# A change to a kernel

A Trainium2 kernel in raw Bass. Each change is traced through the code before it is run; then its result is given, and at the end why.

## The inputs

From the reference program:

~~~python
kernel_name = 'mk_xattn_ffn_d2_seqx_r8_1cbab2'
~~~

The reference program's inputs, by name, type and shape:

~~~text
x: float32 [4, 256, 256]
ctx_1024: float32 [4, 256, 128]
mask_BxS2_bf1: bool [4, 256]
L0_xattn_Wq: float32 [256, 2048]
L0_xattn_Wk: float32 [128, 1024]
L0_xattn_Wv: float32 [128, 1024]
L0_xattn_Wo: float32 [2048, 256]
L0_ffn_Wr: float32 [256, 64]
L0_ffn_router_bias: float32 [64]
L0_ffn_Wg: float32 [64, 256, 64]
L0_ffn_Wu: float32 [64, 256, 64]
L0_ffn_Wd: float32 [64, 64, 256]
L0_ffn_Sg: float32 [2, 256, 256]
L0_ffn_Su: float32 [2, 256, 256]
L0_ffn_Sd: float32 [2, 256, 256]
L1_xattn_in_proj_w: float32 [256, 128]
L1_xattn_conv_w: float32 [256, 1, 4]
L1_xattn_conv_b: float32 [256]
L1_xattn_x_proj_w: float32 [40, 256]
L1_xattn_dt_proj_w: float32 [256, 8]
L1_xattn_dt_proj_b: float32 [256]
L1_xattn_A_log: float32 [256, 16]
L1_xattn_D: float32 [256]
L1_ffn_gate_w: float32 [32, 256]
L1_ffn_gate_up_proj: float32 [32, 192, 256]
L1_ffn_down_proj: float32 [32, 256, 96]
L1_ffn_shared_gate_w: float32 [512, 256]
L1_ffn_shared_up_w: float32 [512, 256]
L1_ffn_shared_down_w: float32 [256, 512]
L1_ffn_shared_expert_gate_w: float32 [1, 256]
~~~

## The kernel

This version passes the check below. Parts that the changes do not touch are left out, as marked.

~~~python
from contextlib import ExitStack
import concourse.bass as bass
from concourse import mybir
F32 = mybir.dt.float32
BF16 = mybir.dt.bfloat16
I32 = mybir.dt.int32
U32 = mybir.dt.uint32
U8 = mybir.dt.uint8
ALU = mybir.AluOpType
ACT = mybir.ActivationFunctionType
DVE_TILES = 6
AX = mybir.AxisListType.X
P = 128
BATCH = 4
SEQ = 256
TOKENS = BATCH * SEQ
D = 256
DC = D // P
TILES = TOKENS // P
# ... lines 20 to 25 left out
STATE = 16
RANK = 8
CONV = 4
INNER = 256
IC = INNER // P
PAD = 4
TOPK = 4
E0, H0, CAP = 64, 64, 64
# ... lines 34 to 40 stand in the diff
BLOCKS += -BLOCKS % 16
ROWS1 = BLOCKS * BLOCK
STEP = 2 * P
AHEAD = 8
STORES = 4
KT = TOPK * TILES
# ... lines 47 to 49 left out
NO_ROW = TOPK * TOKENS
FOLDS = 4
STATES_EACH = 5
UNITS_EACH = 2 * STATES_EACH
UNITS = {False: ((0,), (1,), (2,), (3, 4), (5,), (6,), (7,), (8, 9)),
         True: ((0,), (1, 2), (3,), (4, 5), (6,), (7, 8), (9,), (10, 11))}
BC_BUFS = 3
BC_BUF = (0, 1, 0, 1, 2, 0)
PREP_FOLD = 2 * PAIR * D + 2 * CTX
SMALL = CONV + 3 + STATE
ATTN_SCALE = float(CTX) ** -0.5
class Steps:
    def __init__(self, engine, semaphore):
        self.engine, self.semaphore, self.count = engine, semaphore, 0
# ... lines 64 to 67 left out
    def wait(self, instruction):
        self.engine.wait_ge(self.semaphore, self.mark(instruction))
    def settle(self):
        self.engine.wait_ge(self.semaphore, self.count)
def program(nc, t, out, stop=9):
    with ExitStack() as ctx:
        def sem(name):
            return ctx.enter_context(nc.semaphore(name))
        def sb(name, shape, dt=F32, stack=ctx):
            return stack.enter_context(nc.sbuf_tensor(name, shape, dt))
# ... lines 78 to 80 left out
        bc_dram = dram("bc_dram", (2 * STATE, TOKENS))
        tokens0_dram = dram("tokens0_dram", (TOKENS, D))
        results0_dram = dram("results0_dram", (TOPK * TOKENS, D))
        slots1_dram = dram("slots1_dram", (ROWS1, D))
        results1_dram = dram("results1_dram", (TOPK * TOKENS, D))
        xr = sb("xr", [P, TILES, D])
        xn = sb("xn", [P, TILES, D])
        xnT = sb("xnT", [P, DC, TOKENS])
        y_ssm = sb("y_ssm", [P, IC, TOKENS])
# ... lines 90 to 92 left out
        route1_w = sb("route1_w", [P, DC, E1 + 1])
# ... lines 94 to 96 left out
        zeros = sb("zeros", [P, D])
# ... lines 98 to 101 left out
        row_high = sb("row_high", [P, KT])
# ... lines 103 to 108 left out
        phase1 = ctx.enter_context(ExitStack())
        ctxT = sb("ctxT", [P, TOKENS], stack=phase1)
        ctxN = sb("ctxN", [P, TILES, CTX], stack=phase1)
        ctxN_cur = sb("ctxN_cur", [P, 2, CTX], stack=phase1)
        mask_u8 = sb("mask_u8", [P, BATCH, SEQ], U8, stack=phase1)
        mask_all = sb("mask_all", [P, BATCH, SEQ + 1], stack=phase1)
        mask_cur = sb("mask_cur", [P, SEQ + 1], stack=phase1)
        qk_w = sb("qk_w", [P, GROUPS, PAIR, DC, CTX], stack=phase1)
        vo_w = sb("vo_w", [P, GROUPS, PAIR, D], stack=phase1)
        in_w = sb("in_w", [P, INNER], stack=phase1)
        xproj_w = sb("xproj_w", [P, IC, 2 * STATE + RANK], stack=phase1)
        dtproj_w = sb("dtproj_w", [2 * STATE + RANK, INNER], stack=phase1)
        small_w = sb("small_w", [P, IC, SMALL], stack=phase1)
        a_neg = sb("a_neg", [P, IC, STATE], stack=phase1)
        xpad = sb("xpad", [P, IC, BATCH, PAD + SEQ], stack=phase1)
        u_in = sb("u_in", [P, IC, TOKENS], stack=phase1)
        dt_sb = sb("dt_sb", [P, IC, TOKENS], stack=phase1)
        du_sb = sb("du_sb", [P, IC, TOKENS], stack=phase1)
# ... lines 127 to 133 stand in the diff
        rowinv = sb("rowinv", [P, 2, 4], stack=phase1)
        with ExitStack() as before_mixer:
            fold_w = sb("fold_w", [P, FOLDS, PREP_FOLD], stack=before_mixer)
        b_bc = sb("b_bc", [P, BC_BUFS, TOKENS], stack=phase1)
        c_bc = sb("c_bc", [P, BC_BUFS, TOKENS], stack=phase1)
        qT = sb("qT", [P, 2, PAIR * SEQ], stack=phase1)
        probs = sb("probs", [P, 2, 4, SEQ], stack=phase1)
        probsT = sb("probsT", [P, 2, 2, PAIR * SEQ], stack=phase1)
        attT = sb("attT", [P, 2, PAIR * SEQ], stack=phase1)
        phase1.close()
        hshT = sb("hshT", [P, SC, TOKENS])
# ... lines 145 to 156 left out
        onehot = sb("onehot", [P, KT, E0])
        prod = sb("prod", [P, KT, E0])
        chosen = sb("chosen", [P, TILES * E0], BF16)
        cum = sb("cum", [P, TILES, E0])
        pos = sb("pos", [P, KT])
        over = sb("over", [P, KT])
        slot = sb("slot", [P, KT])
        slot_i = sb("slot_i", [P, KT], I32)
        part_i = sb("part_i", [P, 2, KT], I32)
        part_f = sb("part_f", [P, 2, KT])
        place_hot = sb("place_hot", [P, KT, P], BF16)
        block_hot = sb("block_hot", [P, KT, BLOCKS], BF16)
        block_rows = sb("block_rows", [P, KT, 2, BLOCKS], BF16)
# ... lines 170 to 172 left out
        counts = sb("counts", [P, E1])
        above = sb("above", [P, E1, TILES])
        nblk = sb("nblk", [P, E1])
        blk_end = sb("blk_end", [P, E1])
        first_slot = sb("first_slot", [P, E1])
        ones_row = sb("ones_row", [P, E1])
        behind = prod[0:1].rearrange("p a e -> p (a e)")[:, 0:BLOCKS * E1].rearrange("p (j e) -> p j e", e=E1)
        blk_ef = sb("blk_ef", [1, BLOCKS])
        blk_e = sb("blk_e", [1, BLOCKS], I32)
        sgate = sb("sgate", [P, TILES])
        xb = sb("xb", [P, AHEAD, 2, D])
        ew = sb("ew", [P, AHEAD, 1536])
        xbT = sb("xbT", [P, 2, DC, STEP])
        h_silu = sb("h_silu", [P, 2, 2, P])
        hT = sb("hT", [P, 2, 2, P])
        yb = sb("yb", [P, STORES, 2, D])
        yg = (hshT[:].rearrange("p j t -> p (j t)").rearrange("p (n k d) -> p n k d", n=4, k=TOPK),
              xb[:].rearrange("p n u d -> p (n u d)").rearrange("p (n k d) -> p n k d", n=4, k=TOPK))
# ... lines 191 to 210 left out
        decay_free, decay_set, drive_set, product_set, y_added = (
            sem(n) for n in ("decay_free", "decay_set", "drive_set", "product_set", "y_added"))
# ... lines 213 to 221 left out
        weights_loaded = [sem(f"weights_loaded_{k}") for k in range(AHEAD)]
        class Moe:
            def __init__(self, n, experts, rows, tokens, results):
                self.experts, self.blocks, self.steps = experts, rows // P, rows // STEP
                self.tokens, self.results = tokens, results
# ... lines 227 to 233 left out
                self.scattered = sem("scattered") if n == 1 else None
# ... lines 235 to 248 left out
                self.y_done = sem(f"y_done{n}")
                self.y_copied = sem(f"y_copied{n}")
                self.blocks_ready = sem("blocks_ready") if n == 1 else None
                self.tokens_loaded = (weights_loaded if n else [sem(f"tokens_loaded_{k}") for k in range(AHEAD)])
                self.early_h = EARLY_H[n]
                self.before = 0 if n == 0 else ROWS0 // STEP
                self.combined = sem(f"combined{n}")
                self.scaled = sem(f"results_scaled{n}")
                self.late_combined = sem(f"late_combined{n}")
        y_stored = [sem(f"y_stored_{k}") for k in range(STORES)]
        results_loaded = [sem(f"results_loaded_{a}") for a in range(TILES // 2)]
        moe0 = Moe(0, E0, ROWS0, tokens0_dram, results0_dram)
# ... lines 261 to 269 stand in the diff
            sp.dma_start(xr[:], dst_tokens(t["x"])).then_inc(ld_x, 16)
            sp.dma_start(ctxT[:], t["ctxT"]).then_inc(ld_ctx, 16)
            sp.dma_start(in_w[:], t["in_w"]).then_inc(ld_ssm, 16)
            sp.dma_start(small_w[:], t["small_w"]).then_inc(ld_ssm, 16)
            sp.dma_start(xproj_w[:], t["xproj_w"]).then_inc(ld_ssm, 16)
            sp.dma_start(dtproj_w[2 * STATE:, :], t["dtproj_w"]).then_inc(ld_ssm, 16)
            sp.dma_start(mask_u8[:].rearrange("p b s -> p (b s)"),
                         t["mask"].broadcast_to([P, TOKENS])).then_inc(ld_mask, 16)
            for g in range(FOLDS):
                sp.dma_start(fold_w[:, g, :], t["fold_w"][g]).then_inc(ld_fold[g], 16)
            with sp.Fori(0, GROUPS // FOLDS - 1) as m:
                for g in range(FOLDS):
                    sp.wait_ge(fold_done, FOLDS * m + (g + 1))
                    sp.dma_start(fold_w[:, g, :], t["fold_w"][bass.ds(FOLDS * m + (g + FOLDS), 1)]
                                 .rearrange("a p f -> (a p) f")).then_inc(ld_fold[g], 16)
            sp.dma_start(ctxN[:], dst_tokens(t["ctx"])).then_inc(ld_ctx, 16)
# ... lines 286 to 290 left out
            for r in range(0, TOPK * TOKENS, 2048):
                sp.dma_start(dst_tokens(results0_dram[r:r + 2048, :]),
                             zeros[:].unsqueeze(1).broadcast_to([P, 2048 // P, D])).then_inc(zero_filled, 16)
            sp.wait_ge(xdbl_copied, 2)
            sp.dma_start(bc_dram, xdbl[0:2 * STATE, :]).then_inc(bc_stored, 16)
            sp.wait_ge(bc_stored, 16)
            def spread(n, j):
                for row, dst in ((n, b_bc), (n + STATE, c_bc)):
                    sp.dma_start(dst[:, BC_BUF[j], :], bc_dram[bass.ds(row, 1), :].broadcast_to([P, TOKENS])
                                 ).then_inc(bc_loaded[BC_BUF[j]], 16)
            for j in (0, 1, 4):
                spread(j, j)
            for r in range(0, ROWS1, 2048):
                sp.dma_start(dst_tokens(slots1_dram[r:r + 2048, :]),
# ... lines 305 to 327 stand in the diff
                        sp.wait_ge(moe.y_done, s - (AHEAD - 1))
                        load_weights(s, k)
            def result_loads(moe):
                for k in range(STORES):
                    sp.wait_ge(y_stored[k], 32 * ((moe.before + moe.steps) // STORES))
                by_choice = moe.results.rearrange("(k a p) d -> p k a d", p=P, a=TILES)
                for a in (0, 1, 6, 7, 2, 3, 4, 5):
                    sp.dma_start(results(a), by_choice[:, :, a, :]).then_inc(results_loaded[a // 2], 16)
            def weights0(s, k):
# ... lines 337 to 351 stand in the diff
                sp.dma_start(shared_w[:], t["shared1_w"]).then_inc(ld_shared1, 16)
                result_loads(moe0)
            if stop >= 4:
                expert_loads(moe1, weights1, 3)
                result_loads(moe1)
            if stop >= 4:
                for a in range(0, TILES, 2):
                    if a < DVE_TILES:
                        sp.wait_ge(moe1.combined, a + 2)
                    else:
                        sp.wait_ge(moe1.late_combined, a + 2 - DVE_TILES)
                    sp.dma_start(dst_tokens(out)[:, a:a + 2, :], xr[:, a:a + 2, :]).then_inc(out_stored, 16)
                sp.wait_ge(out_stored, 16 * TILES // 2)
            else:
                if stop == 1:
                    sp.wait_ge(o_taken, BATCH + 1)
                elif stop == 3:
                    sp.wait_ge(z_added, BATCH)
                else:
                    sp.wait_ge(moe0.combined, DVE_TILES)
                    sp.wait_ge(moe0.late_combined, TILES - DVE_TILES)
                sp.dma_start(dst_tokens(out), xr[:]).then_inc(out_stored, 16)
                sp.wait_ge(out_stored, 16)
        @block.gpsimd
        def _(pool):
# ... lines 377 to 393 left out
            nc.gpsimd.iota(row_high[:], pattern=[[1, KT]], base=-KT, channel_multiplier=0,
# ... lines 395 to 405 left out
            def mixer_drive(b, u):
                j, c = u // 2, u % 2
                loads = (-32, -32, 0, 0, None, 32)[j]
                pool.wait_ge(bc_loaded[BC_BUF[j]], b * 32 if loads is None else b * 64 + loads)
                pool.wait_ge(decay_free, b * UNITS_EACH + (u + 1 - UNITS_EACH))
                nc.gpsimd.tensor_tensor(drive[:, c, :], du_sb[:, c, :], b_bc[:, BC_BUF[j], :], ALU.mult
                                        ).then_inc(drive_set, 1)
            def next_sequence(b):
                pool.wait_ge(inv_ready, 8 * b + 8)
                nc.gpsimd.tensor_copy(mask_cur[:], mask_flat[:, bass.ds((b + 1) * (SEQ + 1), SEQ + 1)]
                                      ).then_inc(mask_set, 1)
# ... lines 417 to 430 stand in the diff
                    nc.gpsimd.tensor_tensor(hshT[:, k // 2, k % 2 * 512:(k % 2 + 1) * 512], sh_silu[:, k % 2, :],
                                            sh_up[:, k % 2, :], ALU.mult).then_inc(moe.sh_h_ready, 1)
            def expert_tokens(moe):
                def load(s):
                    for u in range(2):
                        nc.gpsimd.indirect_dma_start(
                            out=xb[:, s % AHEAD, u, :], out_offset=None, in_=moe.tokens,
                            in_offset=bass.IndirectOffsetOnAxis(ap=row_get[:, 2 * s + u:2 * s + u + 1], axis=0),
                            bounds_check=TOKENS - 1, oob_is_err=False).then_inc(moe.tokens_loaded[s % AHEAD], 16)
                def store(s):
                    pool.wait_ge(moe.y_copied, s + 1)
                    for u in range(2):
                        nc.gpsimd.indirect_dma_start(
                            out=moe.results,
                            out_offset=bass.IndirectOffsetOnAxis(ap=row_put[:, 2 * s + u:2 * s + u + 1], axis=0),
                            in_=yb[:, s % STORES, u, :], in_offset=None,
                            bounds_check=TOPK * TOKENS - 1, oob_is_err=False).then_inc(y_stored[s % STORES], 16)
                if moe is moe0:
# ... lines 449 to 452 left out
                    pool.wait_ge(zero_filled, 16 * (TOPK * TOKENS // 2048))
# ... lines 454 to 459 left out
                else:
                    pool.wait_ge(moe.slots_ready, 1)
                    pool.wait_ge(slots_zeroed, 16 * (ROWS1 // 2048))
                    for k in range(TOPK):
                        for a in range(TILES):
                            c = k * TILES + a
                            nc.gpsimd.indirect_dma_start(
                                out=moe.tokens, out_offset=bass.IndirectOffsetOnAxis(ap=slot_i[:, c:c + 1], axis=0),
                                in_=xn[:, a, :], in_offset=None, bounds_check=ROWS1 - 1, oob_is_err=False,
                            ).then_inc(moe.scattered, 16)
# ... lines 470 to 472 left out
            def combine(moe):
                for k in range(TOPK):
                    for a in range(DVE_TILES, TILES):
                        pool.wait_ge(moe.scaled, k * (TILES - DVE_TILES) + a - DVE_TILES + 1)
                        ins = nc.gpsimd.tensor_tensor(xr[:, a, :], xr[:, a, :], results(a)[:, k, :], ALU.add)
# ... lines 478 to 483 left out
            if stop >= 2:
                shared_h(moe0)
                expert_tokens(moe0)
                combine(moe0)
            if stop >= 4:
                shared_h(moe1)
                expert_tokens(moe1)
                combine(moe1)
        @block.tensor
        def _(pe):
            pe.sem_inc(t_done, 1)
# ... lines 495 to 514 left out
            def fold(g):
                first = 4 + 2 * (g % 2)
# ... lines 517 to 532 left out
            def mixer_projection(k):
# ... lines 534 to 543 left out
                else:
# ... lines 545 to 549 left out
                    mm(bank[7][:], dtproj_w[2 * STATE:, c * P:(c + 1) * P],
                       xdbl[2 * STATE:, h * 512:(h + 1) * 512], start=True, stop=True).then_inc(dt_done, 1)
# ... lines 552 to 659 left out
            def shared_out(moe):
                pe.wait_ge(moe.sh_h_ready, moe.early_h)
                pe.wait_ge(moe.late_h_ready, 2 * SC - moe.early_h)
                for a in range(TILES):
                    for j in range(SC):
                        ins = mm(bank[4 + a // 2][:, a % 2 * D:(a % 2 + 1) * D], hshT[:, j, a * P:(a + 1) * P],
                                 shared_w[:, 2048 + j * D:2048 + (j + 1) * D], start=(j == 0), stop=(j == SC - 1))
                    if a % 2:
                        ins.then_inc(moe.sh_y_done, 1)
            def rows_of_slots(moe):
                pe.wait_ge(moe.places_ready, 3)
                n = moe.blocks
                for c in range(KT):
                    ins = mm(bank[3][:, 0:2 * n], place_hot[:, c, :], block_rows[:, c, :, 0:n],
                             start=(c == 0), stop=(c == KT - 1))
                ins.then_inc(moe.rows_done, 1)
            def experts(moe):
                hidden = P if moe is moe0 else H1
                weights_each = 16 if moe is moe0 else 80
                tokens_each = 32 if moe is moe0 else 80
                def turn(s, m, k, first):
                    pe.wait_ge(moe.tokens_loaded[k], tokens_each * m + (tokens_each + 16 * moe.before // AHEAD))
                    if not first:
                        pe.wait_ge(moe.xt_copied, s - 1)
                    for c in range(DC):
                        for u in range(2):
                            ins = nc.tensor.transpose(bank[k % 2][:, (c * 2 + u) * P:(c * 2 + u + 1) * P],
                                                      xb[:, k, u, c * P:(c + 1) * P], ident[:])
                    ins.then_inc(moe.xt_done, 1)
                def gate_up(s, m, k, first):
                    parity = k % 2
                    pe.wait_ge(weights_loaded[k], weights_each * m + (weights_each + 16 * moe.before // AHEAD))
                    pe.wait_ge(moe.xt_copied, s + 1)
                    if not first:
                        pe.wait_ge(moe.h_ready, s - 1)
                    for u in range(2):
                        for w in range(2):
                            for c in range(DC):
                                o = ((u * 2 + w) * DC + c) * hidden
                                ins = mm(bank[2 + parity][0:hidden, (w * 2 + u) * P:(w * 2 + u + 1) * P],
                                         ew[:, k, o:o + hidden], xbT[:, parity, c, u * P:(u + 1) * P],
                                         start=(c == 0), stop=(c == DC - 1))
                    ins.then_inc(moe.gu_done, 1)
                def down(s, k, first):
                    parity = k % 2
                    pe.wait_ge(moe.h_ready, s + 1)
                    if not first:
                        pe.wait_ge(moe.y_copied, s - 1)
                    o = 4 * DC * hidden
                    for u in range(2):
                        ins = mm(bank[4 + parity][:, u * D:(u + 1) * D], hT[0:hidden, parity, u, :],
                                 ew[0:hidden, k, o + u * D:o + (u + 1) * D], start=True, stop=True)
                    ins.then_inc(moe.y_done, 1)
                def steps(m, first, last):
                    for k in range(AHEAD):
                        s = m * AHEAD + k
                        if not (last and k == AHEAD - 1):
                            turn(s + 1, m + (k + 1) // AHEAD, (k + 1) % AHEAD, first and k == 0)
                        gate_up(s, m, k, first and k < 2)
                        if not (first and k == 0):
                            down(s - 1, (k - 1) % AHEAD, first and k < 3)
# ... lines 721 to 729 left out
            def feed_forward(moe, n):
                turn_norm(n)
                route(moe, 4 * min(n, 2))
                if moe is moe1:
                    pe.wait_ge(ld_shared1, 16)
                else:
                    pe.wait_ge(ld_shared, 16)
                for k in range(2 * SC):
# ... lines 738 to 745 stand in the diff
                experts(moe)
            if stop >= 2:
                feed_forward(moe0, 1)
            if stop >= 3:
                for b in range(BATCH):
                    pe.wait_ge(z_gated, b + 1)
                    for lc in range(2):
                        for c in range(IC):
                            ins = nc.tensor.transpose(bank[b][:, lc * D + c * P:lc * D + (c + 1) * P],
                                                      xn[:, 2 * b + c, lc * P:(lc + 1) * P], ident[:])
                    ins.then_inc(zT_done, 1)
            if stop >= 4:
                feed_forward(moe1, 3)
        @block.scalar
        def _(act):
            steps = Steps(act, act_step)
            act.sem_inc(pt_copied, 1)
            act.sem_inc(u_copied, 1)
# ... lines 764 to 783 left out
            def copy_fold(g):
                first = 4 + 2 * (g % 2)
                act.wait_ge(fold_done, g + 1)
                run(qk_flat[:, g * 512:(g + 1) * 512], bank[first][:], ACT.Copy)
                run(vo_flat[:, g * 512:(g + 1) * 512], bank[first + 1][:], ACT.Copy).then_inc(fold_copied, 1)
# ... lines 789 to 793 left out
            def softplus_exp(c):
                act.wait_ge(sp_neg, c + 1)
                run(decay[:, c, :], decay[:, c, :], ACT.Exp).then_inc(sp_exp, 1)
# ... lines 797 to 811 left out
            def decays(b, u):
                j, c = u // 2, u % 2
                act.wait_ge(decay_free, b * UNITS_EACH + (u + 1 - UNITS_EACH))
                run(decay[:, c, :].rearrange("p (b l) -> p b l", b=BATCH)[:, :, 1:],
                    dt_sb[:, c, :].rearrange("p (b l) -> p b l", b=BATCH)[:, :, 1:], ACT.Exp,
                    scale=a_neg[:, c, bass.ds(b * STATES_EACH + (j - STATES_EACH), 1)]).then_inc(decay_set, 1)
            def attention(b, last, beside_mixer=False):
                for hp in range(GROUPS):
# ... lines 820 to 837 left out
                    if beside_mixer:
                        if hp in (3, 4):
                            softplus_exp(hp - 3)
                        if hp == 5:
                            act.wait_ge(sp_one, 1)
                            run(drive[:], du_sb[:], ACT.Ln).then_inc(sp_ln, 1)
# ... lines 844 to 865 left out
            with act.Fori(1, BATCH - 1) as b:
                attention(b, False)
            attention(BATCH - 1, True)
            def feed_forward(moe, n):
# ... lines 870 to 872 left out
                run(expl[:, :, 0:moe.experts], logits[:, :, 0:moe.experts], ACT.Exp)
                if moe is moe1:
                    run(sgate[:], sgate[:], ACT.Exp, scale=-1.0)
                run(top_e[:], top_v[:], ACT.Exp).then_inc(moe.exp_ready, 1)
                for k in range(2 * SC):
                    act.wait_ge(moe.sh_gu_done, k + 1)
                    if k >= 2:
                        if k - 2 < moe.early_h:
                            act.wait_ge(moe.sh_h_ready, k - 1)
                        else:
                            act.wait_ge(moe.late_h_ready, k - 1 - moe.early_h)
                    run(sh_up[:, k % 2, :], bank[6 + k % 2][:], ACT.Copy)
                    run(sh_silu[:, k % 2, :], bank[4 + k % 2][:], ACT.Silu).then_inc(moe.sh_silu_done, 1)
                hidden = P if moe is moe0 else H1
# ... lines 887 to 890 left out
                def silu(s, parity):
                    act.wait_ge(moe.gu_done, s + 1)
                    if moe is moe0:
                        for e in range(2):
                            r = slice(e * H0, (e + 1) * H0)
                            ins = run(h_silu[r, parity, :, r],
                                      bank[2 + parity][r, 0:2 * P].rearrange("p (u t) -> p u t", u=2)[:, :, r],
                                      ACT.Silu)
                    else:
# ... lines 900 to 922 stand in the diff
                        if k == 0:
                            act.wait_ge(results_loaded[a // 2], 64 if moe is moe1 else 32)
                        run(results(a)[:, k, :], results(a)[:, k, :], ACT.Copy, scale=wts[:, k, a:a + 1]
                            ).then_inc(moe.scaled, 1)
            if stop >= 2:
                feed_forward(moe0, 1)
            if stop >= 3:
                norm_std(2)
                for b in range(BATCH):
                    act.wait_ge(ln_out, TILES * 2 + 2 * b + 2)
                    run(xn[:, 2 * b:2 * b + 2, :], xn[:, 2 * b:2 * b + 2, :], ACT.Silu).then_inc(z_ready, 1)
            if stop >= 4:
                feed_forward(moe1, 3)
        @block.vector
# ... lines 937 to 943 stand in the diff
                    ins = v.bn_stats(stats[:, a, :], xr[:, a, :])
                    steps.mark(ins)
                steps.settle()
                for a in range(TILES):
# ... lines 948 to 953 left out
                for a in range(TILES):
                    v.tensor_scalar(xn[:, a, :], xr[:, a, :], moments[:, a, 0:1], rstd[:, a:a + 1],
                                    ALU.subtract, ALU.mult).then_inc(ln_out, 1)
# ... lines 957 to 969 left out
            u4 = u_in[:].rearrange("p c (b l) -> p c b l", b=BATCH)
            for k in range(CONV):
                for c in range(IC):
                    src = xpad[:, c, :, PAD - CONV + 1 + k:PAD - CONV + 1 + k + SEQ]
                    w = small_w[:, c, k:k + 1]
                    if k == 0:
                        ins = v.tensor_scalar(u4[:, c], src, w, None, ALU.mult)
                    else:
                        ins = v.scalar_tensor_tensor(u4[:, c], src, w, u4[:, c], ALU.mult, ALU.add)
# ... lines 979 to 985 left out
            steps.mark(v.tensor_scalar(mask_all[:, :, 0:SEQ], mask_u8[:], 1.0, -MASKED, ALU.subtract, ALU.mult))
            v.tensor_reduce(mask_all[:, :, SEQ], mask_u8[:], AX, ALU.max).then_inc(mask_set, 1)
            dve.wait_ge(a_exp, 1)
            v.tensor_scalar(a_neg[:], a_neg[:], -1.0, None, ALU.mult).then_inc(a_ready, 1)
            def copy_xdbl(h):
                dve.wait_ge(xdbl_done, h + 1)
                v.tensor_copy(xdbl[:, h * 512:(h + 1) * 512], bank[7][0:2 * STATE + RANK, :]).then_inc(xdbl_copied, 1)
            qk_flat = qk_w[:].rearrange("p g j c d -> p (g j c d)")
            vo_flat = vo_w[:].rearrange("p g j d -> p (g j d)")
            def copy_fold(g):
                first = 4 + 2 * (g % 2)
                dve.wait_ge(fold_done, g + 1)
                v.tensor_copy(qk_flat[:, g * 512:(g + 1) * 512], bank[first][:])
                v.tensor_copy(vo_flat[:, g * 512:(g + 1) * 512], bank[first + 1][:]).then_inc(late_fold_copied, 1)
            def softmax_max(i, hp):
                dve.wait_ge(s_done, i + 1)
                v.memset(pace[:], 0.0)
                for j in range(4):
                    ins = v.tensor_tensor_reduce(
                        out=probs[:, hp % 2, j, :], in0=bank[1 + j // 2][:, j % 2 * SEQ:(j % 2 + 1) * SEQ],
                        in1=mask_cur[:, 0:SEQ], scale=1.0, scalar=-3e38, op0=ALU.add, op1=ALU.max,
# ... lines 1007 to 1009 left out
                v.tensor_scalar(negmax[:, hp % 2, :], rowmax[:, hp % 2, :], -ATTN_SCALE, None, ALU.mult
                                ).then_inc(max_ready, 1)
            def softmax_inv(i, hp):
# ... lines 1013 to 1015 left out
                v.tensor_scalar(rowinv[:, hp % 2, :], rowinv[:, hp % 2, :], mask_cur[:, SEQ:SEQ + 1], None,
                                ALU.mult).then_inc(inv_ready, 1)
            def mixer_scan(b, u):
                j, c = u // 2, u % 2
                U = b * UNITS_EACH + (u - UNITS_EACH)
# ... lines 1021 to 1034 stand in the diff
                if hp == 5:
                    steps.settle()
                    dve.wait_ge(sp_one, 1)
                    steps.mark(v.scalar_tensor_tensor(decay[:], du_sb[:], 1.0, decay[:], ALU.subtract, ALU.subtract))
                if hp == 6:
                    dve.wait_ge(sp_ln, 1)
                    steps.settle()
                    steps.mark(v.tensor_tensor(decay[:], drive[:], decay[:], ALU.subtract))
            def mixer_end(hp):
                if hp == 0:
                    copy_xdbl(0)
                if hp == 1:
                    dve.wait_ge(u_ready, 2)
                    for c in range(IC):
                        steps.mark(v.tensor_scalar(y_ssm[:, c, :], u_in[:, c, :], small_w[:, c, CONV + 2:CONV + 3],
                                                   None, ALU.mult))
                if hp in (2, 3):
                    c = hp - 2
                    dve.wait_ge(dt_copied, 2 * c + 2)
                    v.scalar_tensor_tensor(decay[:, c, :], dt_sb[:, c, :], -1.0, dt_sb[:, c, :], ALU.mult, ALU.min
                                           ).then_inc(sp_neg, 1)
                if hp == 4:
                    dve.wait_ge(sp_exp, 2)
                    v.tensor_scalar(du_sb[:], decay[:], 1.0, None, ALU.add).then_inc(sp_one, 1)
                if hp == 6:
                    steps.settle()
                    steps.wait(v.scalar_tensor_tensor(dt_sb[:], dt_sb[:], 0.0, decay[:], ALU.max, ALU.add))
                    for n in range(2):
                        v.memset(decay[:, n, :].rearrange("p (b l) -> p b l", b=BATCH)[:, :, 0:1], 0.0
# ... lines 1064 to 1067 left out
                    v.tensor_tensor(du_sb[:], dt_sb[:], u_in[:], ALU.mult).then_inc(du_ready, 1)
            xr_flat = xr[:].rearrange("p a d -> p (a d)")
            def attention(b, last, beside_mixer=False):
                for hp in range(GROUPS):
                    i = b * GROUPS + hp
                    more = not (last and hp == GROUPS - 1)
                    units = () if beside_mixer else UNITS[last][hp]
# ... lines 1075 to 1079 left out
                    if beside_mixer:
                        mixer_middle(hp)
                    else:
                        mixer_scan(b, units[0])
                    if more:
# ... lines 1085 to 1095 stand in the diff
            dve.wait_ge(mask_set, 2)
            softmax_max(0, 0)
            copy_fold(FOLDS)
            copy_fold(FOLDS + 1)
            softmax_inv(0, 0)
# ... lines 1101 to 1103 left out
            with dve.Fori(1, BATCH - 1) as b:
                attention(b, False)
            attention(BATCH - 1, True)
            dve.wait_ge(o_taken, BATCH + 1)
            def feed_forward(moe, n):
                norm(n)
                E = moe.experts
                lg, ex = logits[:, :, 0:E], expl[:, :, 0:E]
# ... lines 1112 to 1117 stand in the diff
                else:
                    src = bank[0][:, 0:TILES * (E + 1)].rearrange("p (a e) -> p a e", e=E + 1)
                    steps.mark(v.tensor_copy(lg, src[:, :, 0:E]))
                    steps.wait(v.tensor_copy(sgate[:], src[:, :, E]))
                steps.wait(v.tensor_reduce(tmax[:], lg, AX, ALU.max))
# ... lines 1123 to 1134 left out
                steps.wait(v.tensor_tensor(hot.rearrange("p (a e) -> p a e", e=E),
                                           iota_e[:, 0:E].unsqueeze(1).broadcast_to([P, KT, E]),
                                           idxf[:].rearrange("p k a -> p (k a)").unsqueeze(2).broadcast_to([P, KT, E]),
                                           ALU.is_equal))
                with nc.allow_low_precision(reason="sums of zeros and a one are exact"):
                    v.tensor_reduce(chosen[:, 0:TILES * E], hot.rearrange("p (k m) -> p m k", k=TOPK), AX,
                                    ALU.add).then_inc(moe.chosen_ready, 1)
                dve.wait_ge(moe.cum_done, 1)
                cm = cum[:].rearrange("p a e -> p (a e)")[:, 0:TILES * E]
                if moe is moe0:
                    steps.wait(v.tensor_copy(cm, bank[1][:, 0:TILES * E]))
                else:
# ... lines 1147 to 1150 left out
                    steps.wait(v.tensor_reduce(nblk[:], above[:], AX, ALU.add))
                    steps.wait(v.tensor_tensor_scan(blk_end[:], ones_row[:], nblk[:], 0.0, ALU.mult, ALU.add))
                    steps.wait(v.tensor_tensor(first_slot[:], blk_end[:], nblk[:], ALU.subtract))
                    steps.wait(v.tensor_scalar(first_slot[:], first_slot[:], float(BLOCK), None, ALU.mult))
                    steps.wait(v.tensor_tensor(cm.rearrange("p (a e) -> p a e", e=E),
                                               bank[1][:, 0:TILES * E].rearrange("p (a e) -> p a e", e=E),
                                               first_slot[:].unsqueeze(1).broadcast_to([P, TILES, E]), ALU.add))
                steps.wait(v.tensor_tensor(prd.rearrange("p (k m) -> p k m", k=TOPK),
                                           hot.rearrange("p (k m) -> p k m", k=TOPK),
                                           cm.unsqueeze(1).broadcast_to([P, TOPK, TILES * E]), ALU.mult))
                steps.wait(v.tensor_reduce(pos[:], prd.rearrange("p (a e) -> p a e", e=E), AX, ALU.add))
                fidx = idxf[:].rearrange("p k a -> p (k a)")
                fw = wts[:].rearrange("p k a -> p (k a)")
                if moe is moe0:
                    steps.mark(v.tensor_scalar(over[:], pos[:], float(CAP), None, ALU.is_ge))
                    steps.wait(v.scalar_tensor_tensor(slot[:], fidx, float(CAP), pos[:], ALU.mult, ALU.add))
                    v.scalar_tensor_tensor(slot_i[:], over[:], SKIP, slot[:], ALU.mult, ALU.add
                                           ).then_inc(moe.slots_ready, 1)
                else:
                    v.tensor_copy(slot_i[:], pos[:]).then_inc(moe.slots_ready, 1)
                dve.wait_ge(moe.slots_ready, 1)
                def shared_h(first, last):
                    for k in range(first, last):
                        dve.wait_ge(moe.sh_silu_done, k + 1)
# ... lines 1175 to 1187 stand in the diff
                steps.wait(v.tensor_copy(part_f[:], part_i[:]))
                steps.mark(v.tensor_tensor(block_hot[:, :, 0:B], iota_j[:, 0:B].unsqueeze(1).broadcast_to([P, KT, B]),
                                           part_f[:, 0, :].unsqueeze(2).broadcast_to([P, KT, B]), ALU.is_equal))
                v.tensor_tensor(place_hot[:], iota_p[:].unsqueeze(1).broadcast_to([P, KT, P]),
                                part_f[:, 1, :].unsqueeze(2).broadcast_to([P, KT, P]), ALU.is_equal
                                ).then_inc(moe.places_ready, 1)
                steps.settle()
                v.tensor_tensor(block_rows[:, :, 0, 0:B], block_hot[:, :, 0:B],
                                row_high[:].unsqueeze(2).broadcast_to([P, KT, B]), ALU.mult
                                ).then_inc(moe.places_ready, 1)
                v.tensor_scalar(block_rows[:, :, 1, 0:B], block_hot[:, :, 0:B], row_low[:], None, ALU.mult
                                ).then_inc(moe.places_ready, 1)
                if moe is moe0:
                    shared_h(moe.early_h, 2 * SC)
                dve.wait_ge(moe.exp_ready, 1)
                steps.wait(v.tensor_reduce(zsum[:], ex, AX, ALU.add))
                steps.wait(v.reciprocal(zsum[:], zsum[:]))
                steps.wait(v.tensor_tensor(wts[:], top_e[:, :, 0:TOPK].rearrange("p a k -> p k a"),
                                           zsum[:].unsqueeze(1).broadcast_to([P, TOPK, TILES]), ALU.mult))
                steps.wait(v.tensor_reduce(psum4[:], wts[:].rearrange("p k a -> p a k"), AX, ALU.add))
                if moe is moe1:
                    steps.wait(v.tensor_scalar(psum4[:], psum4[:], 1e-20, None, ALU.add))
                steps.wait(v.reciprocal(psum4[:], psum4[:]))
                steps.wait(v.tensor_tensor(wts[:], wts[:], psum4[:].unsqueeze(1).broadcast_to([P, TOPK, TILES]), ALU.mult))
                dve.wait_ge(moe.rows_done, 1)
                steps.wait(v.tensor_scalar(row_f[:, 0:B], bank[3][:, 0:B], float(P), float(NO_ROW), ALU.mult, ALU.add))
                steps.wait(v.tensor_tensor(row_put[:, 0:B], bank[3][:, B:2 * B], row_f[:, 0:B], ALU.add))
                v.tensor_scalar(row_get[:, 0:B], row_put[:, 0:B], TOKENS - 1, None, ALU.bitwise_and
                                ).then_inc(moe.rows_ready, 1)
                if moe is moe1:
                    steps.wait(v.tensor_scalar(sgate[:], sgate[:], 1.0, None, ALU.add))
                    steps.wait(v.reciprocal(sgate[:], sgate[:]))
                for q in range(4):
                    dve.wait_ge(moe.sh_y_done, q + 1)
                    if moe is moe0:
                        v.tensor_tensor(xr[:, 2 * q:2 * q + 2, :], xr[:, 2 * q:2 * q + 2, :],
                                        bank[4 + q][:].rearrange("p (a d) -> p a d", a=2), ALU.add
                                        ).then_inc(moe.sh_y_added, 1)
                    else:
                        for a in range(2):
                            ins = v.scalar_tensor_tensor(xr[:, 2 * q + a, :], bank[4 + q][:, a * D:(a + 1) * D],
                                                         sgate[:, 2 * q + a:2 * q + a + 1], xr[:, 2 * q + a, :],
                                                         ALU.mult, ALU.add)
                        ins.then_inc(moe.sh_y_added, 1)
                dve.wait_ge(moe.sh_y_added, 4)
                hidden = P if moe is moe0 else H1
                if moe is moe0:
                    steps.wait(v.memset(hT[:], 0.0))
                def product(s, parity):
                    dve.wait_ge(moe.silu_done, s + 1)
                    up = bank[2 + parity][:, 2 * P:4 * P].rearrange("p (u t) -> p u t", u=2)
                    if moe is moe0:
                        for e in range(2):
                            r = slice(e * H0, (e + 1) * H0)
                            ins = v.tensor_tensor(hT[r, parity, :, r], h_silu[r, parity, :, r], up[r, :, r], ALU.mult)
                    else:
                        ins = v.tensor_tensor(hT[0:hidden, parity], h_silu[0:hidden, parity], up[0:hidden], ALU.mult)
                    ins.then_inc(moe.h_ready, 1)
                def copy_y(s, k, first):
                    parity = k % 2
                    dve.wait_ge(moe.y_done, s + 1)
                    if not first:
# ... lines 1250 to 1261 left out
                for first in range(0, DVE_TILES, 2):
                    for k in range(TOPK):
                        for a in (first, first + 1):
                            if k == 0:
                                dve.wait_ge(results_loaded[a // 2], 64 if moe is moe1 else 32)
# ... lines 1267 to 1278 left out
            if stop >= 3:
# ... lines 1280 to 1285 left out
                for b in range(BATCH):
                    dve.wait_ge(zT_done, b + 1)
                    v.tensor_tensor(xr[:, 2 * b:2 * b + 2, :], xr[:, 2 * b:2 * b + 2, :],
                                    bank[b][:].rearrange("p (a d) -> p a d", a=2), ALU.add).then_inc(z_added, 1)
                dve.wait_ge(z_added, BATCH)
# ... lines 1291 to 1349 left out
~~~

## The check

Each version is built for the chip and then run in the instruction-level simulator with its race detector on. The run must end, and the outputs must be finite and agree with the reference within bounds. A version can fail by a data race, a semaphore race, a deadlock, NaN or inf, wrong values, a read of memory that it has not written, or a refusal by the build. The simulator fills memory that was never written with NaN and refuses most reads of bytes that still belong to an earlier tile.

## Change 1, to the kernel above

~~~diff
--- before.py
+++ after.py
@@ -34,7 +34,7 @@
 E1, H1 = 32, 96
 SHARED = 512
 SC = SHARED // P
-EARLY_H = 5, 3
+EARLY_H = 5, 2
 ROWS0 = E0 * CAP
 BLOCK = 128
 BLOCKS = E1 + (TOKENS * TOPK - E1) // BLOCK
@@ -127,7 +127,7 @@
         xdbl = sb("xdbl", [2 * STATE + RANK, TOKENS], stack=phase1)
         decay = sb("decay", [P, 2, TOKENS], stack=phase1)
         drive = sb("drive", [P, 2, TOKENS], stack=phase1)
-        state = sb("state", [P, TOKENS], stack=phase1)
+        state = sb("state", [P, 2, TOKENS], stack=phase1)
         rowmax = sb("rowmax", [P, 2, 4], stack=phase1)
         negmax = sb("negmax", [P, 2, 4], stack=phase1)
         rowsum = sb("rowsum", [P, 2, 4], stack=phase1)
@@ -261,9 +261,14 @@
         moe1 = Moe(1, E1, ROWS1, slots1_dram, results1_dram)
         def dst_tokens(ap):
             return ap.rearrange("(a p) d -> p a d", p=P)
-        def load_tokens(engine, s, k):
-            engine.dma_start(xb[:, k], dst_tokens(moe1.tokens[bass.ds(s * STEP, STEP), :])
-                             ).then_inc(moe1.tokens_loaded[k], 16)
+        def load_block_weights(engine, s, k, j):
+            e = engine.value_load(blk_e[0:1, bass.ds(s * 2 + j, 1)], min_val=0, max_val=E1 - 1)
+            engine.dma_start(ew[:, k, j * 384:(j + 1) * 384],
+                             t["experts1_gu"][bass.ds(e, 1)].rearrange("a p f -> (a p) f")
+                             ).then_inc(weights_loaded[k], 16)
+            engine.dma_start(ew[0:H1, k, 768 + j * D:768 + (j + 1) * D],
+                             t["experts1_d"][bass.ds(e, 1)].rearrange("a p f -> (a p) f")
+                             ).then_inc(weights_loaded[k], 16)
         block = ctx.enter_context(nc.Block())
         @block.sync
         def _(sp):
@@ -305,23 +310,22 @@
                              zeros[:].unsqueeze(1).broadcast_to([P, 2048 // P, D])).then_inc(slots_zeroed, 16)
             with sp.Fori(0, BATCH - 2) as m:
                 for done, j, ahead in ((1, 2, 0), (2, 3, 0), (3, 0, 1), (4, 1, 1), (5, 4, 1)):
-                    sp.wait_ge(y_added, UNITS_EACH * m + (2 * done + 1))
+                    sp.wait_ge(y_added, UNITS_EACH * m + (2 * done + 2))
                     spread(STATES_EACH * m + (STATES_EACH * ahead + j), j)
             for done, j in ((1, 2), (2, 3), (3, 5)):
-                sp.wait_ge(y_added, UNITS_EACH * (BATCH - 2) + 2 * done + 1)
+                sp.wait_ge(y_added, UNITS_EACH * (BATCH - 2) + 2 * done + 2)
                 spread(STATES_EACH * (BATCH - 2) + j, j)
             def expert_loads(moe, load_weights, n):
                 if moe is moe0:
+                    sp.wait_ge(y_added, 2 * STATE + 2)
                     sp.wait_ge(ln_out, TILES * (n + 1))
                     sp.dma_start(dst_tokens(moe.tokens), xn[:]).then_inc(moe.tokens_stored, 16)
                 else:
                     sp.wait_ge(moe.blocks_ready, 1)
                 for k in range(AHEAD):
                     load_weights(k, k)
-                if moe is moe1:
-                    sp.wait_ge(moe.scattered, 16 * KT)
-                    for k in range(AHEAD):
-                        load_tokens(sp, k, k)
+                    if moe is moe1:
+                        load_block_weights(sp, k, k, 1)
                 with sp.Fori(1, moe.steps // AHEAD) as m:
                     for k in range(AHEAD):
                         s = m * AHEAD + k
@@ -337,15 +341,7 @@
                 sp.dma_start(ew[:, k, :], t["experts0_w"][bass.ds(s, 1)].rearrange("a p f -> (a p) f")
                              ).then_inc(weights_loaded[k], 16)
             def weights1(s, k):
-                experts = [sp.value_load(blk_e[0:1, bass.ds(s * 2 + j, 1)], min_val=0, max_val=E1 - 1)
-                           for j in range(2)]
-                for j, e in enumerate(experts):
-                    sp.dma_start(ew[:, k, j * 384:(j + 1) * 384],
-                                 t["experts1_gu"][bass.ds(e, 1)].rearrange("a p f -> (a p) f")
-                                 ).then_inc(weights_loaded[k], 16)
-                    sp.dma_start(ew[0:H1, k, 768 + j * D:768 + (j + 1) * D],
-                                 t["experts1_d"][bass.ds(e, 1)].rearrange("a p f -> (a p) f")
-                                 ).then_inc(weights_loaded[k], 16)
+                load_block_weights(sp, s, k, 0)
             if stop >= 2:
                 expert_loads(moe0, weights0, 1)
                 sp.wait_ge(moe0.sh_y_done, 4)
@@ -417,14 +413,27 @@
                 pool.wait_ge(pv_done, 8 * b + 8)
                 nc.gpsimd.tensor_copy(ctxN_cur[:].rearrange("p a d -> p (a d)"),
                                       ctx_flat[:, bass.ds((b + 1) * 2 * CTX, 2 * CTX)]).then_inc(ctx_set, 1)
+            def mixer_add(b, u):
+                c = u % 2
+                pool.wait_ge(product_set, b * UNITS_EACH + (u + 1 - UNITS_EACH))
+                nc.gpsimd.tensor_tensor(y_ssm[:, c, :], y_ssm[:, c, :], state[:, c, :], ALU.add).then_inc(y_added, 1)
             next_sequence(0)
             pool.wait_ge(du_ready, 1)
+            mixer_drive(1, 0)
             with pool.Fori(1, BATCH - 1) as b:
-                for u in range(UNITS_EACH):
+                for u in range(1, UNITS_EACH):
                     mixer_drive(b, u)
+                    if u < UNITS_EACH - 1:
+                        mixer_add(b, u - 1)
                 next_sequence(b)
-            for u in range(2 * STATE - UNITS_EACH * (BATCH - 2)):
+                mixer_drive(b + 1, 0)
+                mixer_add(b, UNITS_EACH - 2)
+                mixer_add(b, UNITS_EACH - 1)
+            last_units = 2 * STATE - UNITS_EACH * (BATCH - 2)
+            for u in range(1, last_units):
                 mixer_drive(BATCH - 1, u)
+                mixer_add(BATCH - 1, u - 1)
+            mixer_add(BATCH - 1, last_units - 1)
             def shared_h(moe):
                 for k in range(moe.early_h):
                     pool.wait_ge(moe.sh_silu_done, k + 1)
@@ -738,8 +747,8 @@
                     shared(moe, k)
                     if k == (2 if moe is moe0 else 0):
                         count(moe)
-                if moe is moe0:
-                    rows_of_slots(moe)
+                    if moe is moe0 and k == 2 * SC - 2:
+                        rows_of_slots(moe)
                 shared_out(moe)
                 if moe is moe1:
                     rows_of_slots(moe)
@@ -900,23 +909,39 @@
                         ins = run(h_silu[0:hidden, parity].rearrange("p u t -> p (u t)"),
                                   bank[2 + parity][0:hidden, 0:2 * P], ACT.Silu)
                     ins.then_inc(moe.silu_done, 1)
+                def load_tokens(s, k):
+                    nc.scalar.dma_start(xb[:, k], dst_tokens(moe.tokens[bass.ds(s * STEP, STEP), :])
+                                        ).then_inc(moe.tokens_loaded[k], 16)
+                def next_weights(s, k, first=False):
+                    if not first:
+                        act.wait_ge(moe.y_done, s - 1)
+                        load_block_weights(nc.scalar, s + (AHEAD - 2), (k - 2) % AHEAD, 1)
+                def next_loads(s, k):
+                    load_tokens(s + AHEAD, k)
+                    next_weights(s, k, first=isinstance(s, int) and s < 2)
+                if moe is moe1:
+                    act.wait_ge(moe.scattered, 16 * KT)
+                    for k in range(AHEAD):
+                        load_tokens(k, k)
                 copy_turned(0, 0)
                 for s in range(AHEAD):
                     copy_turned(s + 1, (s + 1) % 2)
                     silu(s, s % 2)
                     if moe is moe1:
-                        load_tokens(act, s + AHEAD, s)
+                        next_loads(s, s)
                 if moe.steps // AHEAD > 2:
                     with act.Fori(1, moe.steps // AHEAD - 1) as m:
                         for k in range(AHEAD):
                             copy_turned(m * AHEAD + (k + 1), (k + 1) % 2)
                             silu(m * AHEAD + k, k % 2)
                             if moe is moe1:
-                                load_tokens(act, m * AHEAD + (k + AHEAD), k)
+                                next_loads(m * AHEAD + k, k)
                 for s in range(moe.steps - AHEAD, moe.steps):
                     if s < moe.steps - 1:
                         copy_turned(s + 1, (s + 1) % 2)
                     silu(s, s % 2)
+                    if moe is moe1 and s < moe.steps - AHEAD + 2:
+                        next_weights(s, s % AHEAD)
                 act.wait_ge(moe.rows_ready, 1)
                 for k in range(TOPK):
                     for a in range(DVE_TILES, TILES):
@@ -937,7 +962,7 @@
         def _(dve):
             steps = Steps(dve, dve_step)
             dve.sem_inc(o_taken, 1)
-            dve.sem_inc(y_added, 1)
+            dve.sem_inc(y_added, 2)
             v = nc.vector
             def norm(n):
                 for a in range(TILES):
@@ -1021,14 +1046,11 @@
                 dve.wait_ge(decay_set, U + 1)
                 dve.wait_ge(drive_set, U + 1)
                 dve.wait_ge(y_added, U + 1)
-                v.tensor_tensor_scan(state[:], decay[:, c, :], drive[:, c, :], 0.0, ALU.mult, ALU.add
+                v.tensor_tensor_scan(state[:, c, :], decay[:, c, :], drive[:, c, :], 0.0, ALU.mult, ALU.add
                                      ).then_inc(decay_free, 1)
                 dve.wait_ge(decay_free, U + 3)
-                v.tensor_tensor(state[:], state[:], c_bc[:, BC_BUF[j], :], ALU.mult).then_inc(product_set, 1)
-            def mixer_add(b, u):
-                c = u % 2
-                dve.wait_ge(product_set, b * UNITS_EACH + (u + 1 - UNITS_EACH))
-                v.tensor_tensor(y_ssm[:, c, :], y_ssm[:, c, :], state[:], ALU.add).then_inc(y_added, 1)
+                v.tensor_tensor(state[:, c, :], state[:, c, :], c_bc[:, BC_BUF[j], :], ALU.mult
+                                ).then_inc(product_set, 1)
             def mixer_middle(hp):
                 if hp == 1:
                     copy_xdbl(1)
@@ -1085,11 +1107,8 @@
                         softmax_inv(i + 1, hp + 1)
                     if beside_mixer:
                         mixer_end(hp)
-                    else:
-                        mixer_add(b, units[0])
                     for u in units[1:]:
                         mixer_scan(b, u)
-                        mixer_add(b, u)
                 dve.wait_ge(o_done, b + 1)
                 v.tensor_tensor(xr_flat[:, bass.ds(b * 2 * D, 2 * D)], xr_flat[:, bass.ds(b * 2 * D, 2 * D)],
                                 bank[6][:], ALU.add).then_inc(o_taken, 1)
@@ -1112,6 +1131,8 @@
                 hot = onehot[:].rearrange("p a e -> p (a e)")[:, 0:KT * E]
                 prd = prod[:].rearrange("p a e -> p (a e)")[:, 0:KT * E]
                 dve.wait_ge(moe.logits_done, 1)
+                if moe is moe0:
+                    dve.wait_ge(y_added, 2 * STATE + 2)
                 if moe is moe0:
                     steps.wait(v.tensor_tensor(lg, bank[0][:].rearrange("p (a e) -> p a e", e=E),
                                                route_bias[:].unsqueeze(1).broadcast_to([P, TILES, E]), ALU.add))
@@ -1175,13 +1196,13 @@
                         v.tensor_tensor(hshT[:, k // 2, k % 2 * 512:(k % 2 + 1) * 512], sh_silu[:, k % 2, :],
                                         sh_up[:, k % 2, :], ALU.mult).then_inc(moe.late_h_ready, 1)
                 if moe is moe1:
-                    shared_h(moe.early_h, 5)
+                    shared_h(moe.early_h, moe.early_h + 1)
                     steps.wait(v.tensor_tensor(behind, iota_j[0:1, :].unsqueeze(2).broadcast_to([1, BLOCKS, E]),
                                                blk_end[0:1, :].unsqueeze(1).broadcast_to([1, BLOCKS, E]), ALU.is_ge))
                     steps.wait(v.tensor_reduce(blk_ef[:], behind, AX, ALU.add))
                     v.tensor_scalar(blk_e[:], blk_ef[:], float(E - 1), None, ALU.min).then_inc(moe.blocks_ready, 1)
                 if moe is moe1:
-                    shared_h(5, 2 * SC)
+                    shared_h(moe.early_h + 1, 2 * SC)
                 B = moe.blocks
                 steps.mark(v.tensor_scalar(part_i[:, 0, :], slot_i[:], 7, None, ALU.logical_shift_right))
                 steps.wait(v.tensor_scalar(part_i[:, 1, :], slot_i[:], P - 1, None, ALU.bitwise_and))
~~~

### Trace

1. Hunks in order.
 - `EARLY_H` for moe1 goes 3 to 2.
 - `state` becomes [P, 2, TOKENS], 4 KiB more per partition in phase 1.
 - `load_tokens` is replaced by `load_block_weights(engine, s, k, j)`, which touches `blk_e`, `ew`, `weights_loaded`.
 - SP `y_added` thresholds rise by 1; `expert_loads(moe0)` gains a wait for 34; SP drops its `scattered` wait and token loads; `weights1` loads block 0 only.
 - Pool gains `mixer_add` and a new drive/add order.
 - PE issues `rows_of_slots(moe0)` after `shared(moe, 6)`; it uses bank 3.
 - ACT loads all moe1 tokens and block 1 weights from step 8 on.
 - DVE seeds `y_added` with 2, scans into `state[:, c]`, loses its adds, waits for 34 after `logits_done`, and splits `shared_h` at `early_h + 1`.

2. Counts of `EARLY_H = 5, 2`. Pool does k = 0, 1 in moe1. DVE does `shared_h(2, 3)` and `shared_h(3, 8)`, six in all, and `shared_out` waits `late_h_ready` for `2 * SC - early_h` = 6. ACT at k = 2, 3 waits `sh_h_ready` 1, 2; at k = 4 it waits `late_h_ready` 1, given by DVE's k = 2; at k = 7 it waits 4. DVE's k = 2 needs only `sh_silu_done` 3. The counts meet.

3. Does `state` overrun SBUF? The growth is 4096 bytes. Several persistent allocations are left out, so the total cannot be formed; nothing printed shows an overflow.

4. State reuse with two slots. Let U be the unit number, `y_added` = 2 + adds done. `dve.wait_ge(y_added, U + 1)` means U − 1 adds done, units 0 to U−2. The scan of U writes slot U%2, last read by add U−2. U = 0 and 1 pass on the seed; U = 10 needs 11, so add 8; U = 31 needs 32, so add 29. The product waits `decay_free` U + 3 (two seeds from the memsets plus U + 1 scans), so it follows its own scan.

5. Pool read-after-write on `y_ssm`. Does add U see add U−2 with no direct wait between them? Add U waits `product_set` U + 1; product U sits behind DVE's wait for adds through U−2. That completion chain returns to Pool, so two adds to one c are ordered. Adds U−1 and U touch different c. The initial `y_ssm` write by DVE is marked at hp 1 and covered by `steps.settle()` at hp 6, before `du_ready`, which Pool awaits. Each operand of the Pool add is in SBUF, which the engine may read and write.

6. Pool order, b = 1: drive 0 before the loop; drives 1 to 8, each followed by adds 0 to 7; drive 9; `next_sequence`; drive 10; adds 8, 9. Can `next_sequence` block DVE? Drive 9 needs `decay_free` 10, so scan 7, which `UNITS[False]` places at hp 6. Add 7 needs product 7, also hp 6. So the mask for the next sequence does not depend on units 8, 9 of hp 7, wherever DVE's mask wait in hp 7 lies. Scan 8 needs add 6, scan 9 needs add 7, both already issued. Drive 10 needs `decay_free` 11, scan 8; add 8 then frees scan 10. No cycle.
 The final sequence has `last_units` 12: drives 1 to 11 with adds 0 to 10, then add 11. Drive U needs scan U−2, add U−1 needs product U−1, and scan U needs add U−2, issued before drive U. It closes. Drive (3, 0) comes from b = 2.

7. SP spreads and `bc_loaded`. At m = 0, done 1 waits 4: adds 0, 1, so j = 0 is finished in buffer 0 before j = 2 lands. Done 3 waits 8, adds through 5, so j = 2 is finished before the next j = 0. Done 5 waits 12, add 9. Does drive 10, ahead of adds 8 and 9, wait for that? It needs `bc_loaded[0]` of 2·64 − 32 = 96, the initial load, j = 2 and the next j = 0; that last needs only add 5. For b = 3 it needs 160, the count after m = 1. The tail's j = 5 waits 28, adds through U = 25, the last reader of j = 2. An add completes after its product, so the `c_bc` and `b_bc` reads are over.

8. Phase 2 memory over `state` while Pool may still add. Formerly DVE order protected it. Total is 2 + 32 = 34. SP waits 34 before moe0 loads; DVE waits `2 * STATE + 2` = 34 before writing `lg`. ACT's `expl` reads `logits`, so it follows DVE's writes; its exact wait is in lines 870 to 872, left out. ACT's `sh_up` and `sh_silu` come later in ACT's program. Pool's own phase 2 writes follow its adds, and its first waits on `sh_silu_done`. The guard holds in the printed lines.

9. `y_added` has two incrementers. DVE's seed precedes every product in its queue, and Pool's adds follow products, so the increments are ordered.

10. moe1 loads: BLOCKS = 32 + 31 = 63, padded to 64; ROWS1 = 8192; 32 steps. Per slot and turn: weights 64 (from step 8 on SP 32, ACT 32), tokens 16, total 80, as PE's `weights_each` expects. The Trainium skill's DMA page warns that increments of two in-flight DMAs on one semaphore can fill a count. Could turn m + 1's increments meet turn m's wait? Tokens s + 8 follow `silu(s)`, hence gate_up s, which waited for the full 80; SP's weights need down s; ACT's weights s + 8 need `y_done` s + 1. None precedes the wait.

11. ACT weight slots: at s, `y_done` ≥ s − 1 means down s−2 finished; s + 6 goes to slot (k − 2) % 8, the slot of s−2. First is s = 2 loading step 8; the loop through s = 23 loads 29; s = 24, 25 load 30, 31. Steps 0 to 7 come from SP. PE issues down s−2 before gate_up s, so ACT's wait after `silu(s)` cannot block PE.

12. Does ACT read `blk_e` before it is written? It has no `blocks_ready` wait, but `y_done` ≥ 1 follows PE's weight wait, SP's DMA and SP's `blocks_ready` wait. Columns 2s + 1 reach 63. ACT's and SP's `ew` ranges are disjoint by j.

13. Initial ACT token loads overwrite `xb`, which held moe0 results. ACT waits `scattered` 16·32 = 512; Pool scatters after its `combine(moe0)` and after DVE's `slots_ready`, which follows DVE's moe0 combine. `slots1_dram` is complete by then. ACT issued all eight shared silu steps before, so Pool can reach the scatter.

14. `rows_of_slots(moe0)` at k = 6: DVE issues all three `places_ready` before `shared_h(5, 8)`, after `count` at k = 2. The remaining `shared(7)` needs nothing from `rows_done`. Its printed writes use bank 3, while ACT reads shared banks 4 to 7. No cycle.

15. The riskiest access is Pool's `y_ssm`/`state` add beside DVE scans and later phase 2 writes; it is closed by `dve.wait_ge(y_added, U + 1)` and the two waits for 34. Remaining doubt is the unseen space total and ACT's left-out wait. The forecast is that the version passes.

Verdict before the run: it passes the check (chance of passing: 80 in 100).

### Result

The version passed the check.

## Why change 1 passed

A near version failed with a data race:

~~~text
RaceCondition: Single-core race (core 0)
WRITE(ew) without proper synchronization with prior op READ(state) which is Pool instruction #90, but this WRITE is only synchronized with Pool instructions through #89. The current op is SDMA packets on HWDGE queue of SP (qSPDynamicHW) engines 0,1,2,3,4,5,6,7,8,9,10,11,12,13,14,15 (#62 on engine 0).
Prior Instruction I-1022 :  PL TensorTensor wait:S[product_set]>=31 out=[dt.float32@y_ssm_set:[[2048, 128], [1, 1024]]] in=[dt.float32@y_ssm_set:[[2048, 128], [1, 1024]], dt.float32@state_set:[[2048, 128], [1, 1024]]] op=AluOpType.add  update:S[y_added]++1
[cut]
~~~

From that version to this one:

~~~diff
--- before.py
+++ after.py
@@ -318,4 +318,5 @@
             def expert_loads(moe, load_weights, n):
                 if moe is moe0:
+                    sp.wait_ge(y_added, 2 * STATE + 2)
                     sp.wait_ge(ln_out, TILES * (n + 1))
                     sp.dma_start(dst_tokens(moe.tokens), xn[:]).then_inc(moe.tokens_stored, 16)
@@ -1132,4 +1133,6 @@
                 dve.wait_ge(moe.logits_done, 1)
                 if moe is moe0:
+                    dve.wait_ge(y_added, 2 * STATE + 2)
+                if moe is moe0:
                     steps.wait(v.tensor_tensor(lg, bank[0][:].rearrange("p (a e) -> p a e", e=E),
                                                route_bias[:].unsqueeze(1).broadcast_to([P, TILES, E]), ALU.add))
~~~

The change moves `mixer_add` from DVE to Pool, so DVE's program order no longer puts the last reads of `state` before phase 2. `state` is in the `phase1` stack, and `phase1.close()` lets later buffers such as `ew` take its bytes.

DVE waits only `dve.wait_ge(y_added, U + 1)`. For U = 31 that is 32: two seeds plus thirty adds, units 0 to 29. Its `ln_out` signal therefore says nothing of adds 30 and 31.

The near version's message shows this. I-1022 waits `product_set` >= 31, so it is the add of U = 30. The SP write to `ew` is ordered only through Pool #89, likely the drive of U = 31, which the last scan awaits through `drive_set`; the unordered read of `state` is #90. The printed write fits the loads in `weights0`.

`sp.wait_ge(y_added, 2 * STATE + 2)` asks for 34, the two seeds plus 32 adds, before any DMA that `expert_loads` issues for moe0. The same wait on DVE, before `lg` is written, likely guards DVE's phase 2 buffers; no message names such a pair, and a version with only one of the two waits is not run. In the kernel before the change, DVE did the adds ahead of its norm, so `ln_out` covered them. The rule, that a reused byte needs an ordered last reader, comes from the message.

On a chip. No chip run of this version is shown, and a pass in the simulator leaves that open.

The trace in hindsight. The forecast was right. Step 8 decided it: it asked what orders Pool's last adds before phase 2 memory and closed it with both waits for 34. Step 4's count, that the last scan proves only adds through 29, agrees with the message. 

The pass settles step 3's open space total, since the build accepted the 4096 added bytes, and step 8's left-out ACT wait before `expl`, as far as the race detector covers it. It also bears out step 6, where the place of DVE's mask wait in the last head pair was not printed, and step 4, whose two `decay_free` seeds rested partly on left-out lines.

To carry over. When the last readers of a scratch buffer move to another engine, count whether the waits before the reuse of its bytes cover that engine's final instructions: here a wait for 32 left two adds open and 34 covers them.
